# A change to a kernel

A Trainium2 kernel in raw Bass. Each change is traced through the code before it is run; then its result is given, and at the end why.

## The inputs

From the reference program:

~~~python
kernel_name = 'mk_cond_resid_d2_seqx_r2_ee6db1'
~~~

The reference program's inputs, by name, type and shape:

~~~text
x: float32 [32, 128, 512]
cond_64: float32 [32, 64]
fside_16xSxS_0: float32 [16, 128, 128]
mask_BxS_bk0: bool [32, 128]
L0_cond_wt: float32 [8, 512]
L0_cond_wg: float32 [8, 64]
L0_cond_w_gate: float32 [8, 512, 256]
L0_cond_w_up: float32 [8, 512, 256]
L0_cond_w_down: float32 [8, 256, 512]
L0_cond_sw_gate: float32 [512, 512]
L0_cond_sw_up: float32 [512, 512]
L0_cond_sw_down: float32 [512, 512]
L1_cond_g_in: float32 [512]
L1_cond_null_attn_bias: float32 [16]
L1_cond_Wq: float32 [512, 1024]
L1_cond_Wkv: float32 [512, 128]
L1_cond_Wo: float32 [1024, 512]
L1_cond_g_out: float32 [512]
~~~

## The kernel

This version passes the check below. Parts that the changes do not touch are left out, as marked.

~~~python
from contextlib import ExitStack
import concourse.bass as bass
from concourse import mybir
ALU = mybir.AluOpType
ACT = mybir.ActivationFunctionType
AX = mybir.AxisListType
F32 = mybir.dt.float32
F32R = mybir.dt.float32r
BF16 = mybir.dt.bfloat16
I32 = mybir.dt.int32
U8 = mybir.dt.uint8
P = 128
NEG = -1.0e38
# ... lines 14 to 16 left out
def since(eng, sem, count):
    if isinstance(count, int) and count <= 0:
        return
    eng.wait_ge(sem, count)
# ... lines 21 to 28 left out
def split3(pe, out, stat, mov, start, stop):
    (sh, sl), (mh, ml) = stat, mov
    pe.matmul(out, sh, mh, start=start, stop=False)
    pe.matmul(out, sh, ml, start=False, stop=False)
    return pe.matmul(out, sl, mh, start=False, stop=stop)
def moe_attention(nc, x, cond, fside, mask, wt, wg, w_gate, w_up, w_down, sw_gate, sw_up, sw_down,
                  g_in, null_bias, wq, wkv, wo, g_out, out):
    NB, S, H = x.shape
    E, _, M = w_gate.shape
    G = cond.shape[1]
# ... lines 39 to 44 stand in the diff
    MAXT = NT // P
    EARLY = 12
    AHEAD = NB - 2 * EARLY
# ... lines 48 to 53 stand in the diff
    ctx = ExitStack()
    arena = ctx.enter_context(nc.sbuf_tensor("arena", [P, (end - base) // 32 * 32 - 64], U8))
    cursor = {}
    def region(name, at):
        cursor[name] = [at, at]
    def sb(where, name, shape, dt):
        size = {F32: 4, F32R: 4, I32: 4, BF16: 2, U8: 1}[dt]
        for d in shape[1:]:
            size *= d
        t = nc.alloc_sbuf_tensor_at(name, shape, dt, offset=cursor[where][1])
        cursor[where][1] += (size + 31) // 32 * 32
        assert cursor[where][1] <= end, (name, cursor[where][1] - end)
        return t
# ... lines 67 to 71 left out
    region("shared", base + EXPERT_BYTES)
    region("work", base + EXPERT_BYTES + SHARED_BYTES)
    region("route", base + EXPERT_BYTES + SHARED_BYTES + WORK_BYTES)
    region("tiny", base + EXPERT_BYTES + SHARED_BYTES + WORK_BYTES + ROUTE_BYTES)
    region("attn_a", cursor["experts"][0])
# ... lines 77 to 99 stand in the diff
    ones_f = sb("route", "ones_f", [NB, P], F32)
    tok = sb("tiny", "tok", [P, NB], F32)
    rank8 = sb("route", "rank8", [P, E], F32)
    steps128 = sb("route", "steps128", [P, MAXT - 1], F32)
    slots = sb("route", "slots", [P, NSLOT], F32)
    zeros = sb("tiny", "zeros", [P, P], F32)
    wt_row = sb("route", "wt_row", [E, H], F32)
    wg_row = sb("route", "wg_row", [E, G], F32)
    cond_row = sb("route", "cond_row", [NB, G], F32)
    wtT = sb("route", "wtT", [P, KC, E], F32)
    wgT = sb("route", "wgT", [G, E], F32)
    condT = sb("route", "condT", [G, NB], F32)
    glog = sb("route", "glog", [NB, E], F32)
    gdiag = sb("route", "gdiag", [NB, NB, E], F32)
    r = {k: sb("route", "r_" + k, [P, NB, E], F32) for k in ("logit", "oh1", "oh2", "a", "b")}
    picks = sb("route", "picks", [P, NB, E], BF16)
    c = {k: sb("tiny", "c_" + k, [P, NB], F32) for k in ("max1", "max2", "t", "sum", "w1", "w2", "p")}
    small = {k: sb("route", "s_" + k, [P, E], F32) for k in ("n", "tiles", "ends", "base", "z")}
    many = sb("route", "many", [P, E, MAXT - 1], F32)
# ... lines 119 to 127 stand in the diff
    NH = null_bias.shape[0]
    D = G
    QC = NH * D // P
    KW = 2 * D + D + NH
    woh, wol = (sb("attn_a", f"wo_{half}", [P, QC, H], F32R) for half in "hl")
# ... lines 133 to 140 left out
    wq_raw = sb("wq_raw", "wq_raw", [P, 2, NH * D], F32)
    vzh, vzl = (sb("attn_w", f"vz_{half}", [P, 4, 4, D], F32R) for half in "hl")
# ... lines 143 to 147 left out
    kzh, kzl = (sb("attn_b", f"kz_{half}", [P, 2, 2, 2, P], F32R) for half in "hl")
# ... lines 149 to 153 left out
    bias = sb("attn_c", "bias", [P, NH, P], F32)
    null_tmp = sb("prep", "null_tmp", [P, NH * D], F32)
    gout = sb("attn_c", "gout", [P, H], F32)
    wox = sb("attn_c", "wox", [P, H], F32R)
    ident_b = sb("tiny", "ident_b", [P, P], BF16)
    mask_in = sb("prep", "mask_in", [NB, P // 4], I32)
    mneg = sb("tiny", "mneg", [P, P], BF16)
    gin = sb("prep", "gin", [P, KC], F32)
    gin8 = sb("prep", "gin8", [P, KC], F32)
    nkb = sb("prep", "nkb", [P, D], F32)
    nvc = sb("tiny", "nvc", [P, 1], F32)
    nbb = sb("tiny", "nbb", [P, NH], F32)
    SEL = 3 * 32
    region("nvsel", cursor["attn_b"][0] + 16 * 1024)
    nvsel = sb("nvsel", "nvsel", [P, QC * SEL], F32)
    wnull = sb("prep", "wnull", [P, KC, NH], F32)
    wkv_raw = sb("prep", "wkv_raw", [P, KC, 2 * D], F32)
    nln = sb("tiny", "nln", [P, 4, NH], F32)
    a16 = {k: sb("tiny", "a_" + k, [P, NH], F32) for k in ("max", "negm", "shift", "sum", "p0", "tot", "rs")}
    p0pad = sb("attn_w", "p0pad", [P, P], F32)
    p0T = sb("attn_w", "p0T", [P, P], F32R)
    ln = {k: sb("tiny", "ln_" + k, [P, n], F32) for k, n in (("st", 6), ("mv", 2), ("ve", 1), ("rs", 1))}
    fl = {k: sb("tiny", "fl_" + k, [P, n], F32) for k, n in (("st", 6), ("mv", 2), ("ve", 1), ("rs", 1))}
    half_neg = sb("tiny", "half_neg", [P, 1], F32)
    eps = sb("tiny", "eps", [P, 1], F32)
    spare = sb("tiny", "spare", [1, 6], F32)
    cur_y = sb("tiny", "cur_y", [P, 4, 2], I32)
    assert cursor["attn_c"][1] <= cursor["tiny"][0] and cursor["prep"][1] <= prep_end
    x1_dram = nc.dram_tensor("x1_dram", (NT, H), F32, kind="Internal").ap()
    ps = [ctx.enter_context(nc.psum_tensor(f"bank{j}", [P, 512], F32)) for j in range(8)]
    T_, H_, L_, D_ = ps[0], ps[1], ps[2], ps[3]
    GB, UB = ps[4:6], ps[6:8]
    names = {}
    def sem(name):
        names[name] = ctx.enter_context(nc.semaphore(name))
        return names[name]
    consts = sem("consts_written")
    small_in = sem("small_inputs_in")
    raw_in = [sem(f"shared_raw_in{j}") for j in range(3)]
# ... lines 193 to 198 stand in the diff
    raw_ok, lg = sem("early_xT_copied"), sem("early_logits_done")
    route_v, picks_ok, ranks_ok = sem("route_step"), sem("picks_ready"), sem("ranks_done")
# ... lines 201 to 206 left out
    sg, lk, hd = sem("gate_scaled"), sem("leaky_done"), sem("hidden_done")
    ht, hhi, hlo = sem("h_turned"), sem("hT_high"), sem("hT_low")
# ... lines 209 to 220 stand in the diff
    null_s, wn_ok = sem("null_step"), sem("null_weights_ready")
    wk_hi, wk_lo = sem("wk_high"), sem("wk_low")
# ... lines 223 to 237 left out
    def at(i, s, d):
        return i + (s + d) // 4, (s + d) % 4
# ... lines 240 to 242 left out
    ORDER = (("x", "v", "k", "q0", "q1", "p0"), ("x", "v", "q2", "q3", "p0"))
    def event(i, s, what):
# ... lines 245 to 247 left out
        done = [(t, w) for t in range(4) for w in ORDER[t % 2] if 4 * i + t + ahead.get(w, 2) < NB]
        return FIRST + 22 * i + done.index((s, what))
    def bank_of(i, s, what):
        return event(i if isinstance(i, int) else 0, s, what) % 2
# ... lines 252 to 258 stand in the diff
        sp.wait_ge(wk_lo, KC)
        sp.dma_start(gout[:], g_out.rearrange("(a h) -> a h", a=1).to_broadcast([P, H])).then_inc(wo_in, 16)
        def load_mix(i, s):
# ... lines 262 to 266 left out
            sp.dma_start(x1[:, par, :], mix_dram[bass.ts(b, P), :]).then_inc(z_in[par], 16)
        def store_x1(i, s):
# ... lines 269 to 272 left out
            sp.dma_start(x1_dram[bass.ts(b, P), :], x1[:, par, :]).then_inc(x1_out[par], 16)
        def load_resid(i, s):
# ... lines 275 to 277 left out
            sp.dma_start(resid[:, par, :], x1_dram[bass.ts(b, P), :]).then_inc(rb_in[par], 16)
        def store_out(i, s):
# ... lines 280 to 283 left out
            sp.dma_start(out[bass.ds(b, 1)].rearrange("a s h -> (a s) h"), ob[:, par, :]).then_inc(o_out[par], 16)
        load_mix(0, 0)
        load_mix(0, 1)
# ... lines 287 to 292 stand in the diff
        for s in range(2, 4):
            store_x1(0, s)
        def slot(i, s):
            load_mix(*at(i, s, 4))
            load_resid(i, s)
            store_x1(*at(i, s, 4))
            store_out(*at(i, s, -1))
        quads(sp, NB, slot)
        store_out(NB // 4 - 1, 3)
# ... lines 302 to 317 stand in the diff
        pl.wait_ge(edn, NSLOT)
        pl.wait_ge(eyc, NSLOT)
        for j in range(2):
            pl.wait_ge(ys_out[j], 16 * (NSLOT // 2))
        def gather(i, s):
# ... lines 323 to 325 left out
            if isinstance(b, int) and b >= 2 or not isinstance(b, int):
# ... lines 327 to 330 left out
                else:
                    pl.wait_ge(pj, event(*at(i, s, -5), "x") + 1)
# ... lines 333 to 346 left out
        def normal(i, s, hf):
# ... lines 348 to 350 left out
            pl.tensor_tensor(prob[:, hs, :], prob[:, hs, :],
                             a16["rs"][:, hs].unsqueeze(2).to_broadcast([P, NH // 2, P]), ALU.mult).then_inc(norm_ok, 1)
        def finish(i, s):
# ... lines 354 to 357 left out
            pl.tensor_tensor(fl["ve"][:], fl["mv"][:, 1:2], eps[:], ALU.add).then_inc(f_ve, 1)
# ... lines 359 to 361 left out
            pl.tensor_tensor(ob[:, par, :], ob[:, par, :], gout[:], ALU.mult).then_inc(f_g, 1)
            pl.wait_ge(f_g, b + 1)
            pl.wait_ge(rb_in[par], 8 * (b - par) + 16)
# ... lines 365 to 377 stand in the diff
            scale_in(*at(i, s, 4))
            normal(i, s, 1)
            finish(*at(i, s, -1))
        quads(pl, NB, slot)
        finish(NB // 4 - 1, 3)
    def wq_high(act, k):
# ... lines 384 to 386 left out
        act.wait_ge(wq_in[k % 2], 16 * (k // 2 + 1))
        act.activation(wqh[:, k, :], wq_raw[:, k % 2, :], ACT.Copy, scale=gin8[:, k:k + 1]).then_inc(wq_hi, 1)
# ... lines 389 to 391 left out
        act.wait_ge(null_s, 2 * k + 2)
        act.activation(wkh[:, k, 3 * D:KW], wnull[:, k, :], ACT.Copy).then_inc(wk_hi, 1)
# ... lines 394 to 420 left out
    SB = ps[0:4]
    OB = ps[4:6]
# ... lines 423 to 427 left out
    def evacuate(eng, kind):
        mine, done = (pj_hi, pj) if kind == "h" else (pj_lo, pj_hi)
# ... lines 430 to 437 left out
        def v(i, s, m, par):
# ... lines 439 to 441 left out
            if kind == "l":
                ins = eng.scalar_tensor_tensor(nln[:, s, :], src[:, D:D + NH], -1.0, nbb[:], ALU.mult, ALU.subtract)
            ins.then_inc(mine, 1)
        def k(i, s, m, par):
            src, q = bank(m, par), (s // 2) % 2
            for j in range(2):
                rows = slice(j * D, (j + 1) * D)
# ... lines 449 to 451 left out
        def q(i, s, m, par, c):
            src, pr = bank(m, par), (s // 2) % 2
            halves(eng, kind, qTh[:, pr, 2 * c:2 * c + 2, :], qTl[:, pr, 2 * c:2 * c + 2, :],
                   src[:].rearrange("p (c n) -> p c n", c=2)).then_inc(mine, 1)
        def p0(i, s, m, par):
            src, rows = bank(m, par), slice(0, P) if kind == "h" else slice(32, 64)
            halves(eng, kind, p0T[rows, :], p0T[rows, :], src[rows, 0:P]).then_inc(mine, 1)
# ... lines 459 to 465 stand in the diff
            act.wait_ge(shift_ok, 2 * b + hf + 1)
            for h in range(hf * NH // 2, (hf + 1) * NH // 2):
                if h % (NH // 2) == NH // 4:
# ... lines 469 to 473 left out
        def pv(i, s):
# ... lines 475 to 477 left out
            for m in range(2):
# ... lines 479 to 482 left out
                act.activation(oTh[:, cs, :], OB[m][:].rearrange("p (c n) -> p c n", c=QC // 2), ACT.Copy).then_inc(pv_hi, 1)
        def turned(i, s):
            b = 4 * i + s
            for n in range(4):
                act.wait_ge(pt_d, 4 * b + n + 1)
                since(act, pv_d, 2 * b)
                act.activation(pTh[:, 4 * n:4 * n + 4, :], SB[n][:].rearrange("p (h n) -> p h n", h=4), ACT.Copy).then_inc(pt_hi, 1)
        def split_wo(n):
# ... lines 491 to 493 left out
            cs = slice(2 * (n - 3), 2 * (n - 2))
# ... lines 495 to 501 stand in the diff
            exps(i, s, 0)
            projections(i, s, "v", v=v)
            pv(*at(i, s, -1))
# ... lines 505 to 525 left out
    def projections(i, s, which, **make):
        for what in ORDER[s % 2]:
            kind = what[0]
# ... lines 529 to 536 left out
    def attention_vector(dve):
# ... lines 538 to 612 left out
        def out_norm(i, s):
# ... lines 614 to 618 left out
            dve.tensor_scalar(ob[:, par, :], OB[0][:], fl["mv"][:, 0:1], fl["rs"][:, 0:1],
                              ALU.subtract, ALU.mult).then_inc(f_n, 1)
# ... lines 621 to 624 left out
                   SB[n][:].rearrange("p (h n) -> p h n", h=4)).then_inc(pt_lo, 1)
# ... lines 626 to 632 stand in the diff
            if n >= 3:
                dve.wait_ge(wo_hi, n - 2)
                cs = slice(2 * (n - 3), 2 * (n - 2))
# ... lines 636 to 641 stand in the diff
            scores(i, s, 0)
# ... lines 643 to 663 left out
    def attention_tensor(pe):
# ... lines 665 to 667 left out
        def x(i, s, m, par):
# ... lines 669 to 671 left out
            for kk in range(KC):
                mm = pe.transpose(dst[:, kk * P:(kk + 1) * P], y1[:, j, kk * P:(kk + 1) * P], ident[:])
            mm.then_inc(pj, 1)
        def v(i, s, m, par):
# ... lines 676 to 678 left out
            for kk in range(KC):
                mm = split3(pe, dst[:, 0:D + NH], (xnh[:, q_, kk, cols], xnl[:, q_, kk, cols]),
                            (wkh[:, kk, 2 * D:KW], wkl[:, kk, 2 * D:KW]), kk == 0, kk == KC - 1)
            mm.then_inc(pj, 1)
        def columns(dst, w, q_):
            for kk in range(KC):
                mm = split3(pe, dst, (w[0][:, kk, :], w[1][:, kk, :]), (xnh[:, q_, kk, :], xnl[:, q_, kk, :]),
# ... lines 686 to 690 left out
        def q(i, s, m, par, cc):
            dst = bank(m, par)
            for j in range(2):
                cols = slice((2 * cc + j) * P, (2 * cc + j + 1) * P)
                mm = columns(dst[:, j * 2 * P:(j + 1) * 2 * P], (wqh[:, :, cols], wql[:, :, cols]), (s // 2) % 2)
            mm.then_inc(pj, 1)
        def scores(i, s):
# ... lines 698 to 705 left out
            for n in range(4):
# ... lines 707 to 709 left out
                for cc in (2 * n, 2 * n + 1):
                    mm = split3(pe, SB[n][:, (cc % 2) * 2 * P:(cc % 2 + 1) * 2 * P],
# ... lines 712 to 715 left out
        def turn_probs(i, s):
            b = 4 * i + s
            for n in range(4):
                if n % 2 == 0:
                    pe.wait_ge(norm_ok, 2 * b + n // 2 + 1)
                for h in range(4 * n, 4 * n + 4):
                    mm = pe.transpose(SB[n][:, (h % 4) * P:(h % 4 + 1) * P], prob[:, h, :], ident[:])
# ... lines 723 to 727 left out
        def pv(i, s):
# ... lines 729 to 731 left out
            for m in range(2):
# ... lines 733 to 736 left out
                for j in range(2):
                    hs = slice(8 * m + j, 8 * m + 8, 2)
                    mm = split3(pe, OB[m][:], (vzh[:, s, 2 * j:2 * j + 2, :].rearrange("p a d -> p (a d)"),
# ... lines 740 to 742 left out
        def out_projection(i, s):
# ... lines 744 to 753 left out
            pe.matmul(OB[0][:], p0T[:], wox[:], start=False, stop=True).then_inc(wo_d, 1)
        pe.wait_ge(wq_lo, KC)
# ... lines 756 to 760 left out
        for cc in range(QC):
            mm = pe.matmul(SB[0][0:SEL, :], nvsel[:, cc * SEL:(cc + 1) * SEL], wo_raw[:, cc, :],
                           start=(cc == 0), stop=(cc == QC - 1))
        mm.then_inc(nvw_done, 1)
        def slot(i, s):
            scores(i, s)
            projections(i, s, "x", x=x)
            pv(*at(i, s, -1))
            projections(i, s, "vkq", v=v, k=k, q=q)
            out_projection(*at(i, s, -1))
            turn_probs(i, s)
# ... lines 772 to 777 stand in the diff
        with eng.Fori(1, EARLY // 4) as i:
# ... lines 779 to 790 left out
    def _(pl):
        pl.memset(ident[:], 0.0).then_inc(consts, 1)
        pl.memset(below[:], 1.0).then_inc(consts, 1)
# ... lines 794 to 799 stand in the diff
        pl.affine_select(out=below[:], in_=below[:], compare_op=ALU.is_gt, fill=0.0, base=0,
                         pattern=[[1, P]], channel_multiplier=-1).then_inc(consts, 1)
        exact = dict(allow_small_or_imprecise_dtypes=True)
        pl.iota(tok[:], pattern=[[P, NB]], base=0, channel_multiplier=1, **exact).then_inc(consts, 1)
        pl.iota(rank8[:], pattern=[[-1, E]], base=E, channel_multiplier=0, **exact).then_inc(consts, 1)
        pl.iota(steps128[:], pattern=[[P, MAXT - 1]], base=P, channel_multiplier=0, **exact).then_inc(consts, 1)
        pl.iota(slots[:], pattern=[[1, NSLOT]], base=0, channel_multiplier=0, **exact).then_inc(consts, 1)
# ... lines 807 to 820 left out
        def gather(i, s):
# ... lines 822 to 832 left out
            pl.indirect_dma_start(xb[:, s, :], None, x_flat,
                                  bass.IndirectOffsetOnAxis(ap=cur_idx[:, s, :], axis=0)).then_inc(gath[s], 16)
# ... lines 835 to 837 left out
    def _(sp):
# ... lines 839 to 841 left out
        def load_late(m):
            since(sp, et, m - 1)
            sp.dma_start(xe[:, m % 2, :], x[EARLY + m]).then_inc(xe_in[m % 2], 16)
# ... lines 845 to 848 left out
        for m in range(2, AHEAD + 2):
# ... lines 850 to 855 stand in the diff
            sp.dma_start(mix_dram[bass.ts(t, P), :], mixb[:, s % 2, :]).then_inc(mix_out[s % 2], 16)
            if not (isinstance(i, int) and i == NB // 4 - 1):
                sp.dma_start(xb[:, s, :], x[bass.ds(t + 4, 1)].rearrange("a s h -> (a s) h")).then_inc(x_in[s], 16)
        for t in range(EARLY):
# ... lines 860 to 868 stand in the diff
                for q in range(4):
                    sp.wait_ge(scat[q], 2 * 16 * NB // 4)
# ... lines 871 to 877 stand in the diff
                sp.dma_start(nvc[j * D:(j + 1) * D, :], cond[1:2, :].rearrange("a d -> d a")).then_inc(a_small, 16)
        sp.dma_start(nkb[:], cond[0:1, :].to_broadcast([P, D])).then_inc(a_small, 16)
        sp.dma_start(nbb[:], null_bias.rearrange("(a h) -> a h", a=1).to_broadcast([P, NH])).then_inc(a_small, 16)
        sp.dma_start(mask_in[:], mask).then_inc(a_small, 16)
# ... lines 882 to 903 stand in the diff
        attention_sync(sp)
    @block.scalar
    def _(act):
        for j, w in enumerate((sw_gate, sw_up, sw_down)):
            act.dma_start(raw[j][:], w.rearrange("(k p) n -> p k n", p=P)).then_inc(raw_in[j], 16)
        def late_copy(m, bank, buf, read):
            act.wait_ge(et, m + 1)
            since(act, elg, read)
            act.activation(xT0[:, buf], bank[:].rearrange("p (k n) -> p k n", k=KC), ACT.Copy).then_inc(ec, 1)
        for m in range(AHEAD):
            late_copy(m, (T_, D_)[m % 2], m % 2, m - 1)
            if m % 2 and m // 2 < 3:
                act.wait_ge(raw_in[m // 2], 16)
                act.activation(sh_w[m // 2][0][:], raw[m // 2][:], ACT.Copy).then_inc(sh_hi, 1)
        def xhigh(n, par):
            since(act, xt, n + 1)
            since(act, ud, n - 1)
            act.activation(xTh[:, par], T_[:].rearrange("p (k n) -> p k n", k=KC), ACT.Copy).then_inc(xhi, 1)
        def raw_copy(n):
# ... lines 923 to 928 stand in the diff
            if early:
# ... lines 930 to 935 stand in the diff
            if early:
                late_copy(AHEAD + n, T_, 1, AHEAD + n)
# ... lines 938 to 943 stand in the diff
            since(act, ht, n + 1)
            since(act, dd, n)
# ... lines 946 to 956 stand in the diff
                act.activation(c["t"][:], c["p"][:], ACT.Exp).then_inc(exp_ok, 1)
# ... lines 958 to 962 left out
        hhigh(NB - 1)
# ... lines 964 to 970 stand in the diff
                excopy(n + 1, 1 - par)
# ... lines 972 to 978 stand in the diff
            since(act, edn, n + 1)
            if isinstance(n, int) and n < 2:
                act.wait_ge(mix_out[par], 16 * (NB // 2))
            else:
                act.wait_ge(ys_out[par], 8 * (n - par))
            act.activation(yb[:, par, :], UB[par][:], ACT.Copy).then_inc(eyc, 1)
        excopy(0, 0)
        for s in range(4):
            step2(0, s)
        for k in range(KC):
# ... lines 989 to 998 stand in the diff
        dve.wait_ge(prep_t, 1)
# ... lines 1000 to 1002 left out
        count = [0]
        def link(ins):
            ins.then_inc(route_v, 1)
            count[0] += 1
            dve.wait_ge(route_v, count[0])
# ... lines 1008 to 1012 left out
        dve.wait_ge(consts, N_CONST)
# ... lines 1014 to 1045 left out
        def hlow(n):
# ... lines 1047 to 1049 left out
            dve.tensor_tensor(hTl[:], H_[:].rearrange("p (k n) -> p k n", k=KC), hTh[:].bitcast(F32),
                              ALU.subtract).then_inc(hlo, 1)
        def leaky(n, par):
            since(dve, sg, n + 1)
            dve.tensor_tensor(act_h[:, par, :], act_h[:, par, :], GB[par][:], ALU.max).then_inc(lk, 1)
        def hidden(n, par):
            since(dve, ud, n + 1)
            since(dve, lk, n + 1)
            dve.tensor_tensor(act_h[:, par, :], act_h[:, par, :], UB[par][:], ALU.mult).then_inc(hd, 1)
        def mix(n, par, slot):
            if isinstance(n, int) and n < 0:
                return
            since(dve, dd, n + 1)
# ... lines 1063 to 1076 stand in the diff
            link(dve.reciprocal(c["sum"][:], c["sum"][:]))
            link(dve.tensor_tensor(c["w2"][:], c["t"][:], c["sum"][:], ALU.mult))
            link(dve.scalar_tensor_tensor(c["p"][:], c["sum"][:], TINY, c["w2"][:], ALU.add, ALU.add))
            link(dve.reciprocal(c["p"][:], c["p"][:]))
# ... lines 1081 to 1095 left out
            link(dve.tensor_tensor_scan(small["ends"][:], small["tiles"][:], small["z"][:], 0.0, ALU.add, ALU.add))
            link(dve.tensor_tensor(small["base"][:], small["ends"][:], small["tiles"][:], ALU.subtract))
            link(dve.tensor_scalar(small["base"][:], small["base"][:], float(P), None, ALU.mult))
        def slots_of_tokens():
            link(dve.tensor_tensor(tb, tb, ta, ALU.subtract))
            link(dve.tensor_tensor(ta, tb, over_t(small["base"][:]), ALU.add))
            link(dve.tensor_tensor(tb, ta, L_[:, 0:NB * E].rearrange("p (t e) -> p t e", e=E), ALU.add))
            for k, oh in enumerate((oh1, oh2)):
# ... lines 1104 to 1108 left out
                else:
                    link(step)
# ... lines 1111 to 1118 stand in the diff
            if t == EARLY:
                first_pick()
            if t == EARLY + 1:
# ... lines 1122 to 1127 left out
            if t == NB - 2:
                dve.wait_ge(ids_T, 1)
                dve.tensor_copy(idx[:], L_[:, 0:NSLOT]).then_inc(idx_ok, 1)
        shared_steps(dve, step1, after1)
# ... lines 1132 to 1150 stand in the diff
            with dve.Fori(1 + 4 * k, 5 + 4 * k) as i:
                for s in range(4):
                    step2(i, s)
# ... lines 1154 to 1160 stand in the diff
        pe.wait_ge(consts, N_CONST)
        pe.wait_ge(small_in, 16 * N_SMALL)
# ... lines 1163 to 1167 left out
        def late_turn(m, par, bank):
            pe.wait_ge(xe_in[par], 8 * (m - par) + 16)
            for k in range(KC):
                mm = pe.transpose(bank[:, k * P:(k + 1) * P], xe[:, par, k * P:(k + 1) * P], ident[:])
            mm.then_inc(et, 1)
        def logits(t, buf, done):
            o = L_[:, bass.ds(t * E, E)]
            for k in range(KC):
                mm = pe.matmul(o, xT0[:, buf, k, :], wtT[:, k, :], start=(k == 0), stop=(k == KC - 1))
            mm.then_inc(done, 1)
# ... lines 1178 to 1191 left out
        def turn(i, s, early):
# ... lines 1193 to 1200 left out
            for k in range(KC):
                mm = pe.transpose(T_[:, k * P:(k + 1) * P], xb[:, s, k * P:(k + 1) * P], ident[:])
            mm.then_inc(xt, 1)
        def turn_h(n, par):
# ... lines 1205 to 1208 left out
            for k in range(KC):
                mm = pe.transpose(H_[:, k * P:(k + 1) * P], act_h[:, par, k * P:(k + 1) * P], ident[:])
            mm.then_inc(ht, 1)
        def project(bank, par, w):
            for k in range(KC):
                mm = split3(pe, bank[:], (xTh[:, par, k], xTl[:, par, k]), (w[0][:, k], w[1][:, k]),
                            k == 0, k == KC - 1)
            return mm
        def down(n):
# ... lines 1218 to 1221 left out
            for k in range(KC):
                mm = split3(pe, D_[:], (hTh[:, k], hTl[:, k]), (sh_w[2][0][:, k], sh_w[2][1][:, k]),
# ... lines 1224 to 1246 left out
        def after1(t):
# ... lines 1248 to 1252 left out
            if t == NB - 2:
                pe.wait_ge(ids_row_in, 16)
                pe.transpose(L_[:, 0:NSLOT], id_row[:], ident[0:NSLOT, 0:NSLOT]).then_inc(ids_T, 1)
# ... lines 1256 to 1258 left out
        def eturn(i, s):
# ... lines 1260 to 1262 left out
            for k in range(KC):
                mm = pe.transpose(T_[:, k * P:(k + 1) * P], xb[:, s, k * P:(k + 1) * P], ident[:])
            mm.then_inc(ext, 1)
        def eturn_h(n, par):
            if isinstance(n, int) and n < 0:
                return
            since(pe, ehd, n + 1)
            since(pe, ehc, n)
# ... lines 1271 to 1305 stand in the diff
        turn_h(NB - 1, (NB - 1) % 2)
        down(NB - 1)
# ... lines 1308 to 1318 left out
def kernel(x, cond_64, fside_16xSxS_0, mask_BxS_bk0, L0_cond_wt, L0_cond_wg, L0_cond_w_gate, L0_cond_w_up,
# ... lines 1320 to 1331 left out
    ins = [nc.dram_tensor(f"in_{name}_dram", a.shape, mybir.dt.from_np(a.dtype), kind="ExternalInput").ap()
# ... lines 1333 to 1338 left out
~~~

## The check

Each version is built for the chip and then run in the instruction-level simulator with its race detector on. The run must end, and the outputs must be finite and agree with the reference within bounds. A version can fail by a data race, a semaphore race, a deadlock, NaN or inf, wrong values, a read of memory that it has not written, or a refusal by the build. The simulator fills memory that was never written with NaN and refuses most reads of bytes that still belong to an earlier tile.

## Change 1, to the kernel above

~~~diff
--- before.py
+++ after.py
@@ -39,6 +39,8 @@
     SM = sw_gate.shape[1]
     KC = H // P
     MC = M // P
+    ROW = 2 * M
+    assert H == ROW
     NT = NB * S
     NSLOT = 2 * NT // P + E
     NSLOT = (NSLOT + 3) // 4 * 4
@@ -48,6 +50,8 @@
     x_flat = x.rearrange("b s h -> (b s) h")
     mix_dram = nc.dram_tensor("mix_dram", (NT, H), F32, kind="Internal").ap()
     ids_dram = nc.dram_tensor("ids_dram", (NSLOT * P, 1), F32, kind="Internal").ap()
+    PAIRS = E * (KC + MC) // 2
+    lo_dram = nc.dram_tensor("lo_dram", (PAIRS, P, 2 * ROW), F32, kind="Internal").ap()
     ys_dram = nc.dram_tensor("ys_dram", (NSLOT * P, H), F32, kind="Internal").ap()
     base = (nc.sbuf_base + 31) // 32 * 32
     end = nc.sbuf_usable_end
@@ -77,23 +81,28 @@
     region("attn_w", cursor["shared"][0])
     region("attn_b", cursor["work"][0])
     region("attn_c", cursor["route"][0])
-    wgu = sb("experts", "wgu", [P, E, KC, 2 * M], F32)
-    wdn = sb("experts", "wdn", [P, E, MC, H], F32)
+    ex_w = sb("experts", "ex_w", [P, E, KC + MC, ROW], F32R)
     raw = [sb("stage", f"raw{j}", [P, KC, SM], F32) for j in range(3)]
     sh_w = [[sb("shared", f"sw{j}{half}", [P, KC, SM], F32R) for half in "hl"] for j in range(3)]
     xb = sb("work", "xb", [P, 4, H], F32)
-    xT0 = sb("work", "xT0", [P, 2, KC, P], F32)
-    region("prep", cursor["work"][1])
     xTh = sb("work", "xTh", [P, 2, KC, P], F32R)
     xTl = sb("work", "xTl", [P, 2, KC, P], F32R)
+    region("prep", cursor["work"][1])
     act_h = sb("work", "act_h", [P, 2, SM], F32)
     hTh = sb("work", "hTh", [P, KC, P], F32R)
     hTl = sb("work", "hTl", [P, KC, P], F32R)
     prep_end = cursor["work"][1]
     mixb = sb("work", "mixb", [P, 2, H], F32)
     eact = sb("work", "eact", [P, 2, M], F32)
-    ehT = sb("work", "ehT", [P, 2, MC, P], F32)
+    ehTh = sb("work", "ehTh", [P, MC, P], F32R)
+    ehTl = sb("work", "ehTl", [P, MC, P], F32R)
+    region("ex_lo", cursor["work"][1])
+    ex_lo = sb("ex_lo", "ex_lo", [P, 2, KC + MC, ROW], F32R)
+    xT0 = sb("work", "xT0", [P, 2, KC, P], F32)
     xe = sb("work", "xe", [P, 2, H], F32)
+    region("split", cursor["route"][0])
+    ex_high = sb("split", "ex_high", [P, 2 * ROW], F32R)
+    ex_low = sb("split", "ex_low", [P, 2, 2 * ROW], F32R)
     ident = sb("tiny", "ident", [P, P], F32)
     below = sb("route", "below", [P, P], BF16)
     ones_b = sb("route", "ones_b", [P, P], BF16)
@@ -119,9 +128,13 @@
     per_slot = sb("route", "per_slot", [P, NSLOT, E - 1], F32)
     pos = sb("tiny", "pos", [P, NB, 2], I32)
     e_of_slot = sb("tiny", "e_of_slot", [P, 4 + NSLOT], I32)
+    low_of_slot = sb("tiny", "low_of_slot", [P, 4 + NSLOT], I32)
+    tile_ends = sb("tiny", "tile_ends", [P, E], I32)
+    signs = sb("tiny", "signs", [P, E - 1], F32)
     cur_pos = sb("tiny", "cur_pos", [P, 4, 2], I32)
     cur_tok = sb("tiny", "cur_tok", [P, 4, 1], F32)
-    id_row = sb("tiny", "id_row", [NSLOT, P], F32)
+    region("id_row", cursor["ex_lo"][1])
+    id_row = sb("id_row", "id_row", [NSLOT, P], F32)
     idx = sb("tiny", "idx", [P, NSLOT], I32)
     cur_idx = sb("tiny", "cur_idx", [P, 4, 1], I32)
     yb = mixb
@@ -193,6 +206,9 @@
     sh_hi, sh_lo = sem("shared_high_split"), sem("shared_low_split")
     prep_t, prep_c = sem("router_weights_turned"), sem("router_weights_copied")
     experts_in = sem("expert_weights_in")
+    wh, wl, wc = sem("expert_high_made"), sem("expert_low_made"), sem("expert_high_buffer_free")
+    low_out = [sem(f"expert_low_stored{s}") for s in range(2)]
+    low_in = sem("expert_low_in")
     x_in = [sem(f"x_tile_in{s}") for s in range(4)]
     xe_in = [sem(f"late_tile_in{s}") for s in range(2)]
     et, ec, elg = sem("late_turned"), sem("late_copied"), sem("late_logits_done")
@@ -209,12 +225,13 @@
     mixed = sem("mix_ready")
     mix_out = [sem(f"mix_stored{s}") for s in range(2)]
     gath = [sem(f"gathered{s}") for s in range(4)]
-    ext, exc = sem("e_x_turned"), sem("e_xT_copied")
+    ext, exh, exc = sem("e_x_turned"), sem("e_xT_high"), sem("e_xT_low")
     egu, esg, elk, ehd = sem("e_gate_up_done"), sem("e_gate_scaled"), sem("e_leaky_done"), sem("e_hidden_done")
-    eht, ehc, edn, eyc = sem("e_h_turned"), sem("e_hT_copied"), sem("e_down_done"), sem("e_y_copied")
+    eht, ehh, ehc, edn, eyc = sem("e_h_turned"), sem("e_hT_high"), sem("e_hT_low"), sem("e_down_done"), sem("e_y_copied")
     ys_out = [sem(f"ys_stored{s}") for s in range(2)]
-    N_FILLS, N_CONST = 5, 11
+    N_FILLS, N_CONST = 7, 13
     N_SMALL = 3
+    bias_ok = sem("bias_masked")
     a_small, bias_in, wq_in, wo_in = sem("attn_small_in"), sem("bias_in"), [sem("wq_in0"), sem("wq_in1")], sem("wo_in")
     a_const, g8_ok = sem("attn_consts"), sem("gain_scaled")
     wq_hi, wq_lo = sem("wq_high"), sem("wq_low")
@@ -252,7 +269,7 @@
     def wait_apart(eng, sem, count, word):
         eng.wait_ge(sem, count)
         eng.memset(spare[:, word:word + 1], 0.0)
-    N_ASMALL = 7
+    N_ASMALL, N_ACONST = 7, 9
     def attention_sync(sp):
         sp.wait_ge(edn, NSLOT)
         sp.wait_ge(null_s, 2 * KC)
@@ -287,6 +304,7 @@
         for j in range(2):
             sp.wait_ge(y_in[j], 32)
         sp.dma_start(wo_raw[:], wo.rearrange("(c p) n -> p c n", p=P)).then_inc(wo_in, 16)
+        sp.dma_start(bias[:], fside.rearrange("h i j -> i h j")).then_inc(bias_in, 16)
         for s in range(2):
             store_x1(0, s)
             load_mix(0, s + 2)
@@ -302,16 +320,13 @@
         for j in range(2):
             sp.wait_ge(o_out[j], 16 * (NB // 2))
     def attention_gpsimd(pl):
-        pl.wait_ge(bias_in, 16)
-        pl.affine_select(out=bias[:], in_=bias[:], compare_op=ALU.is_ge, fill=NEG, base=0,
-                         pattern=[[0, NH], [-1, P]], channel_multiplier=1).then_inc(a_const, 1)
         pl.memset(half_neg[:], -0.5).then_inc(a_const, 1)
         pl.memset(eps[:], EPS).then_inc(a_const, 1)
         pl.tensor_copy(ident_b[:], ident[:]).then_inc(a_const, 1)
         pl.wait_ge(wq_lo, KC)
         pl.wait_ge(wk_lo, KC)
         pl.wait_ge(null_s, 2 * KC)
-        for z in (vzh, vzl, wox, p0pad):
+        for z in (vzh, vzl, p0pad):
             pl.memset(z[:].bitcast(F32), 0.0).then_inc(a_const, 1)
         pl.tensor_copy(cur_y[:], pos[:, 0:4, :])
         pl.drain()
@@ -365,13 +380,16 @@
             pl.tensor_tensor(ob[:, par, :], ob[:, par, :], resid[:, par, :], ALU.add).then_inc(f_o, 1)
         for s in range(2):
             gather(0, s)
-        for z in (kzh, kzl):
+        for z in (kzh, kzl, wox):
             pl.memset(z[:].bitcast(F32), 0.0).then_inc(a_const, 1)
-        pl.wait_ge(a_const, 10)
+        pl.wait_ge(a_const, N_ACONST)
         for s in range(4):
             scale_in(0, s)
             if s < 2:
                 gather(0, s + 2)
+        pl.wait_ge(bias_in, 16)
+        pl.affine_select(out=bias[:], in_=bias[:], compare_op=ALU.is_ge, fill=NEG, base=0,
+                         pattern=[[0, NH], [-1, P]], channel_multiplier=1).then_inc(bias_ok, 1)
         def slot(i, s):
             gather(*at(i, s, 4))
             normal(i, s, 0)
@@ -459,7 +477,7 @@
         return x, v, k, q, p0
     def attention_scalar(act):
         act.wait_ge(edn, NSLOT)
-        act.wait_ge(a_const, 10)
+        act.wait_ge(a_const, N_ACONST)
         x, v, k, q, p0 = evacuate(act, "h")
         def exps(i, s, hf, halfway=lambda: None):
             b = 4 * i + s
@@ -495,7 +513,7 @@
             act.activation(woh[:, cs, :], wo_raw[:, cs, :], ACT.Copy).then_inc(wo_hi, 1)
         first(x, v, k, q, split_wo)
         act.wait_ge(nvw_done, 1)
-        act.wait_ge(a_const, 10)
+        act.wait_ge(a_const, N_ACONST)
         act.activation(wox[0:SEL, :], SB[0][0:SEL, :], ACT.Copy).then_inc(wox_hi, 1)
         def slot(i, s):
             projections(i, s, "x", x=x)
@@ -626,7 +644,7 @@
         for s in range(2):
             norm_in(0, s)
             norm_apply(0, s)
-        dve.wait_ge(a_const, 10)
+        dve.wait_ge(a_const, N_ACONST)
         def between(n):
             if n < 4:
                 (norm_apply if n % 2 else norm_in)(0, 2 + n // 2)
@@ -636,6 +654,7 @@
                 dve.tensor_tensor(wol[:, cs, :], wo_raw[:, cs, :], woh[:, cs, :].bitcast(F32),
                                   ALU.subtract).then_inc(wo_lo, 1)
         first(x, v, k, q, between)
+        dve.wait_ge(bias_ok, 1)
         dve.wait_ge(wox_hi, 1)
         dve.tensor_tensor(wox[64:SEL, :], SB[0][64:SEL, :], wox[64:SEL, :].bitcast(F32), ALU.subtract).then_inc(wox_lo, 1)
         def slot(i, s):
@@ -772,6 +791,10 @@
         quads(pe, NB, slot)
         pv(NB // 4 - 1, 3)
         out_projection(NB // 4 - 1, 3)
+    assert PAIRS == 2 * (NB - 4 - EARLY - 4)
+    ex_rows = ex_w[:].rearrange("p e (a b) n -> p (e a) (b n)", b=2)
+    def pair(i, s, u):
+        return 8 * (i - (EARLY // 4 + 1)) + 2 * s + u
     def shared_steps(eng, step, after=lambda t: None):
         for s in range(4):
             step(0, s, True)
@@ -794,6 +817,8 @@
         pl.memset(ones_b[:], 1.0).then_inc(consts, 1)
         pl.memset(ones_f[:], 1.0).then_inc(consts, 1)
         pl.memset(zeros[:], 0.0).then_inc(consts, 1)
+        pl.memset(signs[:, 0:E - 1:2], 1.0).then_inc(consts, 1)
+        pl.memset(signs[:, 1:E - 1:2], -1.0).then_inc(consts, 1)
         pl.wait_ge(consts, N_FILLS)
         pl.affine_select(out=ident[:], in_=ident[:], compare_op=ALU.not_equal, fill=1.0, base=0,
                          pattern=[[-1, P]], channel_multiplier=1).then_inc(consts, 1)
@@ -850,6 +875,10 @@
             load_late(m)
         sp.wait_ge(consts, N_CONST)
         sp.dma_start(ids_dram.rearrange("(a b) o -> a (b o)", b=P), zeros[0:NSLOT, :]).then_inc(ids_zero, 16)
+        def load_low(e):
+            n = PAIRS // E
+            sp.dma_start(ex_lo[:, e % 2].bitcast(F32).rearrange("p (a b) n -> p a (b n)", b=2),
+                         lo_dram[n * e:n * (e + 1)].rearrange("a p n -> p a n")).then_inc(low_in, 16)
         def store_mix(i, s):
             t = 4 * i + s
             sp.wait_ge(mixed, t + 1)
@@ -860,9 +889,18 @@
             store_mix(t // 4, t % 4)
             if AHEAD + 2 + t < NB - EARLY:
                 load_late(AHEAD + 2 + t)
-        with sp.Fori(EARLY // 4, NB // 4 - 1) as i:
+        for s in range(4):
+            store_mix(EARLY // 4, s)
+        with sp.Fori(EARLY // 4 + 1, NB // 4 - 1) as i:
             for s in range(4):
+                for u in range(2):
+                    q = pair(i, s, u)
+                    sp.wait_ge(wl, q + 1)
+                    sp.dma_start(lo_dram[bass.ds(q, 1)].rearrange("a p n -> (a p) n"), ex_low[:, u, :].bitcast(F32)).then_inc(low_out[u], 16)
                 store_mix(i, s)
+        for u in range(2):
+            sp.wait_ge(low_out[u], 16 * PAIRS // 2)
+        load_low(0)
         for s in range(4):
             store_mix(NB // 4 - 1, s)
             if s == 0:
@@ -871,7 +909,6 @@
                 sp.dma_start(id_row[:], ids_dram.rearrange("(a b) o -> a (b o)", b=P)).then_inc(ids_row_in, 16)
         sp.wait_ge(idx_ok, 1)
         sp.wait_ge(dd, NB)
-        sp.dma_start(bias[:], fside.rearrange("h i j -> i h j")).then_inc(bias_in, 16)
         with nc.allow_non_contiguous_dma(reason="columns of a few hundred elements"):
             sp.dma_start(gin[:], g_in.rearrange("(k p) -> p k", p=P)).then_inc(a_small, 16)
             for j in range(2):
@@ -882,22 +919,14 @@
         sp.dma_start(wkv_raw[:], wkv.rearrange("(k p) n -> p k n", p=P)).then_inc(a_small, 16)
         for k in range(2):
             sp.dma_start(wq_raw[:, k, :], wq[k * P:(k + 1) * P, :]).then_inc(wq_in[k], 16)
-        def store_y(i, s):
-            n = 4 * i + s
-            sp.wait_ge(eyc, n + 1)
-            sp.dma_start(ys_dram[bass.ts(n, P), :], yb[:, s % 2, :]).then_inc(ys_out[s % 2], 16)
-        for s in range(4):
-            store_y(0, s)
-        for k in range(KC):
-            with sp.Fori(1 + 4 * k, 5 + 4 * k) as i:
-                for s in range(4):
-                    store_y(i, s)
-            if k < 2:
-                sp.wait_ge(wq_hi, k + 1)
-                sp.wait_ge(null_s, 2 * (k + 1))
-                sp.dma_start(wq_raw[:, k, :], wq[(k + 2) * P:(k + 3) * P, :]).then_inc(wq_in[k], 16)
-        for s in range(4):
-            store_y(NSLOT // 4 - 1, s)
+        for e in range(1, E):
+            sp.wait_ge(low_in, 16 * e)
+            if e >= 2:
+                done = sp.value_load(tile_ends[0:1, e - 2:e - 1], min_val=1, max_val=NSLOT)
+                sp.wait_ge(edn, done)
+            else:
+                sp.wait_ge(wc, PAIRS + 1)
+            load_low(e)
         for s in range(2):
             sp.wait_ge(mix_out[s], 16 * (NB // 2))
             sp.wait_ge(ys_out[s], 16 * (NSLOT // 2))
@@ -923,6 +952,13 @@
             since(act, xt, n + 1)
             since(act, lg, n)
             act.activation(xT0[:, 0], T_[:].rearrange("p (k n) -> p k n", k=KC), ACT.Copy).then_inc(raw_ok, 1)
+        def split_high(i, s, u):
+            if isinstance(i, int):
+                return
+            q = pair(i, s, u)
+            act.wait_ge(wc, q + 1)
+            act.activation(ex_high[:], ex_rows[:, bass.ds(q, 1), :].bitcast(F32).rearrange("p a n -> p (a n)"),
+                           ACT.Copy).then_inc(wh, 1)
         def step1(i, s, early):
             n, par = 4 * i + s, s % 2
             last = isinstance(i, int) and n == NB - 1
@@ -930,6 +966,8 @@
                 raw_copy(n + 1)
             if not last:
                 xhigh(n + 1, 1 - par)
+            if not early:
+                split_high(i, s, 0)
             since(act, gd, n + 1)
             since(act, ht, n - 1)
             act.activation(act_h[:, par, :], GB[par][:], ACT.Copy, scale=LEAK).then_inc(sg, 1)
@@ -938,6 +976,8 @@
                 if isinstance(i, int):
                     load_expert(n)
             hhigh(n - 1)
+            if not early:
+                split_high(i, s, 1)
         def hhigh(n):
             if isinstance(n, int) and n < 0:
                 return
@@ -946,11 +986,15 @@
             act.activation(hTh[:], H_[:].rearrange("p (k n) -> p k n", k=KC), ACT.Copy).then_inc(hhi, 1)
         def load_expert(e):
             for j, w in enumerate((w_gate, w_up)):
-                act.dma_start(wgu[:, e, :, j * M:(j + 1) * M], w[e].rearrange("(k p) m -> p k m", p=P)).then_inc(experts_in, 16)
-            act.dma_start(wdn[:, e], w_down[e].rearrange("(k p) n -> p k n", p=P)).then_inc(experts_in, 16)
+                act.dma_start(ex_w[:, e, 0:KC, j * M:(j + 1) * M].bitcast(F32),
+                              w[e].rearrange("(k p) m -> p k m", p=P)).then_inc(experts_in, 16)
+            act.dma_start(ex_w[:, e, KC:, :].bitcast(F32), w_down[e].rearrange("(k p) n -> p k n", p=P)).then_inc(experts_in, 16)
         def after1(t):
-            if t < EARLY + 4:
-                load_expert(4 + t - EARLY)
+            if t < EARLY + 2:
+                load_expert(4 + 2 * (t - EARLY))
+                load_expert(5 + 2 * (t - EARLY))
+            if t == EARLY + 3:
+                act.wait_ge(experts_in, 16 * 3 * E)
             if t == EARLY + 2:
                 act.wait_ge(soft_ok, 1)
                 act.activation(r["a"][:], r["b"][:], ACT.Exp).then_inc(exp_ok, 1)
@@ -964,7 +1008,7 @@
         def excopy(n, par):
             since(act, ext, n + 1)
             since(act, egu, n - 1)
-            act.activation(xT0[:, par], T_[:].rearrange("p (k n) -> p k n", k=KC), ACT.Copy).then_inc(exc, 1)
+            act.activation(xTh[:, par], T_[:].rearrange("p (k n) -> p k n", k=KC), ACT.Copy).then_inc(exh, 1)
         def step2(i, s):
             n, par = 4 * i + s, s % 2
             if not (isinstance(i, int) and n == NSLOT - 1):
@@ -972,7 +1016,20 @@
             since(act, egu, n + 1)
             since(act, eht, n - 1)
             act.activation(eact[:, par, :], GB[par][:, 0:M], ACT.Copy, scale=LEAK).then_inc(esg, 1)
+            ehhigh(n - 1)
             ycopy(n - 1, 1 - par)
+            store_y(n - 2, par)
+        def ehhigh(n):
+            if isinstance(n, int) and n < 0:
+                return
+            since(act, eht, n + 1)
+            since(act, edn, n)
+            act.activation(ehTh[:], H_[:, 0:M].rearrange("p (k n) -> p k n", k=MC), ACT.Copy).then_inc(ehh, 1)
+        def store_y(n, par):
+            if isinstance(n, int) and n < 0:
+                return
+            since(act, eyc, n + 1)
+            act.dma_start(ys_dram[bass.ts(n, P), :], yb[:, par, :]).then_inc(ys_out[par], 16)
         def ycopy(n, par):
             if isinstance(n, int) and n < 0:
                 return
@@ -989,10 +1046,16 @@
             with act.Fori(1 + 4 * k, 5 + 4 * k) as i:
                 for s in range(4):
                     step2(i, s)
+            if k == 1 or k == 2:
+                act.wait_ge(wq_lo, k)
+                act.dma_start(wq_raw[:, k - 1, :], wq[(k + 1) * P:(k + 2) * P, :]).then_inc(wq_in[k - 1], 16)
             wq_high(act, k)
         for s in range(4):
             step2(NSLOT // 4 - 1, s)
+        ehhigh(NSLOT - 1)
         ycopy(NSLOT - 1, (NSLOT - 1) % 2)
+        store_y(NSLOT - 2, NSLOT % 2)
+        store_y(NSLOT - 1, (NSLOT - 1) % 2)
         attention_scalar(act)
     @block.vector
     def _(dve):
@@ -1063,14 +1126,32 @@
             if not (isinstance(n, int) and n < 2):
                 dve.wait_ge(mix_out[par], 8 * (n - par))
             dve.tensor_tensor(mixb[:, par, :], xb[:, slot, :], D_[:], ALU.add).then_inc(mixed, 1)
+        def split_low(i, s, u):
+            if isinstance(i, int):
+                return
+            q = pair(i, s, u)
+            rows = ex_rows[:, bass.ds(q, 1), :].rearrange("p a n -> p (a n)")
+            dve.wait_ge(wh, q + 1)
+            dve.tensor_tensor(ex_low[:, u, :], rows.bitcast(F32), ex_high[:].bitcast(F32), ALU.subtract).then_inc(wl, 1)
+            dve.tensor_copy(rows, ex_high[:]).then_inc(wc, 1)
+        def low_stored(i, s, u):
+            if not isinstance(i, int):
+                dve.wait_ge(low_out[u], 8 * (pair(i, s, u) - u) + 16)
         def step1(i, s, early):
             n, par = 4 * i + s, s % 2
             if not (isinstance(i, int) and n == NB - 1):
                 xlow(n + 1, 1 - par)
+            if not early:
+                split_low(i, s, 0)
             leaky(n, par)
             hlow(n - 1)
             hidden(n, par)
+            if not early:
+                low_stored(i, s, 0)
+                split_low(i, s, 1)
             mix(n - 1, 1 - par, (s + 3) % 4)
+            if not early:
+                low_stored(i, s, 1)
         def weights_of_tokens():
             dve.wait_ge(exp_ok, 2)
             link(dve.tensor_reduce(c["sum"][:], ta, AX.X, ALU.add))
@@ -1111,8 +1192,12 @@
             link(dve.tensor_tensor(per_slot[:], slots[:].unsqueeze(2).to_broadcast([P, NSLOT, E - 1]),
                                    small["ends"][:, 0:E - 1].unsqueeze(1).to_broadcast([P, NSLOT, E - 1]), ALU.is_ge))
             link(dve.tensor_reduce(many_flat, per_slot[:], AX.X, ALU.add))
-            dve.tensor_copy(e_of_slot[:, 4:], many_flat).then_inc(route_v, 1)
-            count[0] += 1
+            link(dve.tensor_copy(e_of_slot[:, 4:], many_flat))
+            link(dve.tensor_tensor(per_slot[:], per_slot[:], signs[:].unsqueeze(1).to_broadcast([P, NSLOT, E - 1]), ALU.mult))
+            link(dve.tensor_reduce(many_flat, per_slot[:], AX.X, ALU.add))
+            link(dve.tensor_copy(low_of_slot[:, 4:], many_flat))
+            link(dve.tensor_copy(tile_ends[:], small["ends"][:]))
+            dve.memset(spare[:, 5:6], 0.0).then_inc(wc, 1)
         many_flat = many[:].rearrange("p a b -> p (a b)")[:, 0:NSLOT]
         xlow(0, 0)
         def after1(t):
@@ -1132,19 +1217,27 @@
         hlow(NB - 1)
         mix(NB - 1, (NB - 1) % 2, 3)
         names["route_total"] = count[0]
-        def ehcopy(n, par):
+        def exlow(n, par):
+            since(dve, exh, n + 1)
+            since(dve, egu, n - 1)
+            dve.tensor_tensor(xTl[:, par], T_[:].rearrange("p (k n) -> p k n", k=KC), xTh[:, par].bitcast(F32),
+                              ALU.subtract).then_inc(exc, 1)
+        def ehlow(n):
             if isinstance(n, int) and n < 0:
                 return
-            since(dve, eht, n + 1)
-            since(dve, edn, n - 1)
-            dve.tensor_copy(ehT[:, par], H_[:, 0:M].rearrange("p (k n) -> p k n", k=MC)).then_inc(ehc, 1)
+            since(dve, ehh, n + 1)
+            dve.tensor_tensor(ehTl[:], H_[:, 0:M].rearrange("p (k n) -> p k n", k=MC), ehTh[:].bitcast(F32),
+                              ALU.subtract).then_inc(ehc, 1)
         def step2(i, s):
             n, par = 4 * i + s, s % 2
-            ehcopy(n - 1, 1 - par)
+            if not (isinstance(i, int) and n == NSLOT - 1):
+                exlow(n + 1, 1 - par)
+            ehlow(n - 1)
             since(dve, esg, n + 1)
             dve.tensor_tensor(eact[:, par, :], eact[:, par, :], GB[par][:, 0:M], ALU.max).then_inc(elk, 1)
             since(dve, elk, n + 1)
             dve.tensor_tensor(eact[:, par, :], eact[:, par, :], GB[par][:, M:2 * M], ALU.mult).then_inc(ehd, 1)
+        exlow(0, 0)
         for s in range(4):
             step2(0, s)
         for k in range(KC):
@@ -1154,7 +1247,7 @@
             wq_low(dve, k)
         for s in range(4):
             step2(NSLOT // 4 - 1, s)
-        ehcopy(NSLOT - 1, (NSLOT - 1) % 2)
+        ehlow(NSLOT - 1)
         attention_vector(dve)
     @block.tensor
     def _(pe):
@@ -1271,35 +1364,38 @@
             for k in range(MC):
                 mm = pe.transpose(H_[:, k * P:(k + 1) * P], eact[:, par, k * P:(k + 1) * P], ident[:])
             mm.then_inc(eht, 1)
-        def edown(n, par, e):
+        def halves_of(tile, row):
+            return (ex_w[:, bass.ds(tile[0], 1), row, :].rearrange("p a n -> p (a n)"),
+                    ex_lo[:, bass.ds(tile[1], 1), row, :].rearrange("p a n -> p (a n)"))
+        def edown(n, par, tile):
             if isinstance(n, int) and n < 0:
                 return
             since(pe, ehc, n + 1)
             since(pe, eyc, n - 1)
             for k in range(MC):
-                mm = pe.matmul(UB[par][:], ehT[:, par, k], wdn[:, bass.ds(e, 1), k, :].rearrange("p a n -> p (a n)"),
-                               start=(k == 0), stop=(k == MC - 1))
+                mm = split3(pe, UB[par][:], (ehTh[:, k], ehTl[:, k]), halves_of(tile, KC + k), k == 0, k == MC - 1)
             mm.then_inc(edn, 1)
         def expert(n):
-            return pe.value_load(e_of_slot[0:1, bass.ds(4 + n, 1)], min_val=0, max_val=E - 1)
-        def step2(i, s, e_prev):
+            return (pe.value_load(e_of_slot[0:1, bass.ds(4 + n, 1)], min_val=0, max_val=E - 1),
+                    pe.value_load(low_of_slot[0:1, bass.ds(4 + n, 1)], min_val=0, max_val=1))
+        def step2(i, s, before):
             n, par = 4 * i + s, s % 2
             if not (isinstance(i, int) and n == NSLOT - 1):
                 eturn(i + (s == 3), (s + 1) % 4)
-            e = expert(n)
+            tile = expert(n)
             if s == 0 and not (isinstance(i, int) and i == 0):
-                e_prev = expert(n - 1)
+                before = expert(n - 1)
             since(pe, exc, n + 1)
             since(pe, ehd, n - 1)
+            pe.wait_ge(low_in, 16 * (tile[0] + 1))
             for k in range(KC):
                 if k == KC // 2:
                     eturn_h(n - 1, 1 - par)
-                mm = pe.matmul(GB[par][:], xT0[:, par, k], wgu[:, bass.ds(e, 1), k, :].rearrange("p a n -> p (a n)"),
-                               start=(k == 0), stop=(k == KC - 1))
+                mm = split3(pe, GB[par][:], (xTh[:, par, k], xTl[:, par, k]), halves_of(tile, k), k == 0, k == KC - 1)
             mm.then_inc(egu, 1)
-            edown(n - 1, 1 - par, e_prev)
-            return e
-        pe.wait_ge(experts_in, 16 * 3 * E)
+            edown(n - 1, 1 - par, before)
+            return tile
+        pe.wait_ge(wc, PAIRS + 1)
         pe.wait_ge(route_v, names["route_total"])
         pe.wait_ge(xlo, NB)
         eturn(0, 0)
~~~

### Trace

1. The diff in order.
 - Sizes: `ROW = 2 * M`, `assert H == ROW`, `PAIRS`, `lo_dram`.
 - SBUF: `ex_w` (F32R) replaces `wgu`/`wdn`. `xT0` moves, and `prep` starts after `xTl`. `ehTh`/`ehTl` replace `ehT`. New regions are `ex_lo`, `split` (`ex_high`, `ex_low`) and `id_row`. New `tiny` tiles are `low_of_slot`, `tile_ends`, `signs`.
 - Semaphores: `wh, wl, wc`, `low_out[2]`, `low_in`, `exh`, `ehh`, `bias_ok`. `N_FILLS` goes 5 to 7, `N_CONST` 11 to 13, and `N_ACONST` is 9.
 - Attention: the `bias` load and mask move later; the `wox` fill moves after the first gathers.
 - Sync: low-half stores join the mix stores, `load_low` is added, and `store_y` leaves.
 - Scalar: `split_high`, two expert loads per step, `ehhigh`, `store_y`, `wq_raw` reloads.
 - Vector: `split_low`, `low_stored`, parity table, `exlow`, `ehlow`.
 - Tensor: `split3` in the expert phase, with `low_in` waits.

2. Sizes. H fits one bank per row and `H == ROW`, so H=512 gives M=256, KC=4, MC=2. `PAIRS = 3E` and `assert PAIRS == 2 * (NB - 4 - EARLY - 4)` with EARLY=12 agree for E=8, NB=32: both 24. NSLOT is 72, matching the four loops of 4 trips between the first and last group. `pair(4,0,0)=0` and `pair(6,3,1)=23`. The index range closes.

3. Constants. Two memsets of `signs` are added before `wait_ge(consts, N_FILLS)`, so 5+2=7 and 11+2=13. For `a_const`, one affine_select now increments `bias_ok` instead, so 10-1=9: `half_neg`, `eps`, `ident_b`, three of the first z loop, three of the second. These counts close.

4. Tables. `signs` alternates +1, -1, so the sum over the first e comparisons is e mod 2, which is the buffer number of `ex_lo[:, e % 2]`. Each new DVE operation on the tables goes through `link`, so in-place `per_slot` and reused `many_flat` are waited for. `tile_ends` is linked before `dve.memset(spare[:, 5:6], 0.0).then_inc(wc, 1)`, and SP waits `wc >= PAIRS + 1` before its first `value_load`. Closed.

5. Expert loads and first split. `after1` at t=15 has `act.wait_ge(experts_in, 16 * 3 * E)`, before trip i=4. For q=0, ACT waits `wc >= 1`, writes `ex_high`, and increments `wh`. DVE waits `wh >= 1`, writes `ex_low[:, 0]` (`wl`=1), then copies `ex_high` over the rows (`wc`=2). The ACT and DVE handshake closes by itself, provided the table code runs before step 16; its call site is left out.

6. The store handshake. Question: can SP issue the store that DVE waits for?
 SP order: `for s in range(4): store_mix(EARLY // 4, s)`, i.e. t=12..15, then `Fori(4, 7)` with, per s, two low stores and afterwards `store_mix(i, s)`. `store_mix` begins `sp.wait_ge(mixed, t + 1)`.
 So before the first low store, SP must see `mixed >= 16`.

7. Who makes `mixed` 16? `mix` increments it once per tile, from `mix(0)`. It is called as `mix(n - 1, 1 - par, (s + 3) % 4)` inside `step1(n)`, with one last call after the loop. Hence `mix(15)` runs in DVE `step1` for n=16, i=4, s=0.

8. DVE order for n=16, where i is the loop register and `early` is false: `xlow(17)`, `split_low(4,0,0)`, `leaky(16)`, `hlow(15)`, `hidden(16)`, `low_stored(4,0,0)`, `split_low(4,0,1)`, `mix(15)`, `low_stored(4,0,1)`.
 `low_stored` is `dve.wait_ge(low_out[u], 8 * (pair(i, s, u) - u) + 16)`. For u=0, pair=0, that is 8*0+16 = 16.
 The first 16 of `low_out[0]` comes only from SP's store of pair 0 itself. It does not name an earlier store.

9. Values at that point: `mixed`=15 (mix(14) ran in step 15), `wl`=1, `low_out[0]`=0. SP sits in `store_mix(3, 3)` waiting for `mixed >= 16`. DVE sits in `low_stored(4,0,0)` waiting for `low_out[0] >= 16`. DVE cannot reach `mix(15)`, and SP cannot reach the pair-0 store. The cycle is closed.

10. Could anything else break it? `mixed` has one increment site, the tensor_tensor in `mix`. `low_out` has one, the `lo_dram` store in the SP loop. Both engines execute their streams in order; the Trainium skill describes each engine as having its own instruction stream and program counter, synchronised only through semaphores, so SP does not skip a wait to issue a later DMA. The part of `shared_steps` that gives the i ranges is partly left out, but `pair` subtracts `EARLY // 4 + 1` and `split_low` returns for integer i, which with SP's range puts the first split at i=4, n=16. Even at a middle trip the same cycle stands: SP's `store_mix(n-1)` precedes the stores of n, and `mix(n-1)` follows `low_stored(n, 0)`.

11. Remaining places, briefly.
 - `load_low` keeps one DMA in flight: `sp.wait_ge(low_in, 16 * e)` precedes load e. Reuse of buffer e%2 waits for `edn` at the end of expert e-2.
 - `ex_low` and `ex_high` lie over `route`; the last `ex_high` read precedes `mix(26)` on DVE, and SP passes `store_mix(6,3)` (mixed 28) before `load_low(0)`, so that order holds.
 - `store_y(n-2)` on ACT: `ycopy(3)` in step 4 needs `ys_out[1] >= 16`, and store 1 was issued in step 3. Closed.
 - `ehTh` is single-buffered: `ehhigh(n)` waits `edn >= n`, and `ehlow` follows `ehh`. Closed.
 - `prep` holds 4096+128+32+32+256+256+2048 = 6848 bytes, within the 8192 of `act_h`, `hTh`, `hTl`. Closed.
 - `EXPERT_BYTES`, `WORK_BYTES` and the place of `stage` are left out, so their totals are not formed.

12. Weighing. The wait cycle between SP and DVE at n=16 is certain on every schedule and comes before any `ex_lo` load or expert tile. The forecast is a hang: SP on `mixed >= 16`, DVE on `low_out[0] >= 16`, the other engines stopping behind them.

Verdict before the run: it deadlocks (chance of passing: 4 in 100).

### Result

The version failed with a data race.

~~~text
RaceCondition: Single-core race (core 0)
WRITE(ex_w_49) without proper synchronization with prior op READ(ex_w_49) which is DVE instruction #147, but this WRITE is only synchronized with DVE instructions through #145.
Prior Instruction I-3516 : DVE TensorTensor out=[dt.float32r@ex_low_73_set:[[2048, 128], [1, 1024]]] in=[dt.float32@ex_w_49_set:R[DVE_tmp_3521][[24576, 128], [1, 1024]], dt.float32@ex_high_72_set:[[1024, 128], [1, 1024]]] op=AluOpType.subtract  update:S[expert_low_made]++1
Current Instruction I-3523 : DVE TensorCopy out=[dt.float32r@ex_w_49_set:R[DVE_tmp_3521][[24576, 128], [1, 1024]]] in=[dt.float32r@ex_high_72_set:[[1024, 128], [1, 1024]]]  update:S[expert_high_buffer_free]++1
~~~

## Trying a fix

The prior instruction I-3516 is the DVE subtraction in `split_low`, which reads `rows` in `ex_w` and increments `wl`. The current instruction I-3523 is the next line, `dve.tensor_copy(rows, ex_high[:])`, which overwrites those rows. The change put no wait between them, so the WRITE is ordered only through DVE #145, not #147. Step 5 called this handshake closed. The subtraction for pair q makes `wl` q + 1, so DVE must wait for that count before copying. The cycle of steps 6 to 9 lies behind it: SP needs `mixed` 16 before storing pair 0, while DVE needs that store before `mix(15)`. SP must store the low halves of step n before mix n - 1, the order in which DVE makes them.

~~~diff
--- before.py
+++ after.py
@@ -890,5 +890,5 @@
             if AHEAD + 2 + t < NB - EARLY:
                 load_late(AHEAD + 2 + t)
-        for s in range(4):
+        for s in range(3):
             store_mix(EARLY // 4, s)
         with sp.Fori(EARLY // 4 + 1, NB // 4 - 1) as i:
@@ -898,5 +898,6 @@
                     sp.wait_ge(wl, q + 1)
                     sp.dma_start(lo_dram[bass.ds(q, 1)].rearrange("a p n -> (a p) n"), ex_low[:, u, :].bitcast(F32)).then_inc(low_out[u], 16)
-                store_mix(i, s)
+                store_mix(*at(i, s, -1))
+        store_mix(NB // 4 - 2, 3)
         for u in range(2):
             sp.wait_ge(low_out[u], 16 * PAIRS // 2)
@@ -1134,4 +1135,5 @@
             dve.wait_ge(wh, q + 1)
             dve.tensor_tensor(ex_low[:, u, :], rows.bitcast(F32), ex_high[:].bitcast(F32), ALU.subtract).then_inc(wl, 1)
+            dve.wait_ge(wl, q + 1)
             dve.tensor_copy(rows, ex_high[:]).then_inc(wc, 1)
         def low_stored(i, s, u):
~~~

The new wait completes the read before the copy. SP now stores mixes 12 to 14 first, then 15 to 26 inside the loop and 27 after it. All 32 mixes are still stored once, and `load_low(0)` still follows `mixed` 28. No space is added. Left-out lines or overlaid regions may hide another fault, but the printed order favours a pass. Chance of passing: 69 in 100.

The patched version passed the check.

The run confirms that the patched version ends without a reported race and with outputs in bounds; it was not run on a chip. The wait cures the race, and the moved mix stores take away the cycle of steps 6 to 9, though no run tested either hunk alone. The split and the stored low halves stay.

## Why change 1 failed

The rule that decides, from the message, is that a Vector compute instruction that overwrites bytes with another tensor's data, as this copy does, also needs a wait or an explicit drain, before it, that covers the completion of an earlier Vector compute instruction's read of the same bytes. Before the change nothing rewrote the expert weights in place: `wgu` and `wdn` were loaded and then only read by the printed lines. `wl` is raised only by the subtraction, once per pair, so the added wait is real ordering.

The second rule is that an engine may not wait for a store that the storing engine issues only after a count which the waiting engine raises later.

For the chip the race is unclear. The Trainium skill's Vector page measures a same-engine read after a write as unsafe without a wait, and says that a next instruction that is not held starts earlier. Here the order is the other one, a write after a read, and nothing was run on a chip.

The trace in hindsight. Step 5 fell short. Its "The ACT and DVE handshake closes by itself" holds between the two engines, but it checked only that crossing and assumed that two neighbouring Vector instructions on `rows` need nothing. The printed code shows the contrary habit: `hidden` has `since(dve, lk, n + 1)` after `leaky` on the same engine, and `link` waits after each routing step.

Step 12's forecast of a hang missed the reported failure: it weighed a hang and left the race out. On DVE the `split_low(4,0,0)` pair comes before `low_stored(4,0,0)`, so the race is met before the wait of steps 6 to 9.

Steps 6 to 9 hold on a recount, with the trips of `shared_steps`, which are partly left out, inferred from `pair` and the SP loop. That cycle was not run, since the race stopped the version first. The patched version lacks it: `range(3)` and `store_mix(*at(i, s, -1))` place the pair stores before the store that needs `mix(n - 1)`, and `store_mix(NB // 4 - 2, 3)` takes the remaining tile.

To carry over. When a change adds a write after an instruction on the same engine that reads the same bytes, look for an explicit drain between the two, or for a wait that covers the reader's completion, whether through its own increment or through one ordered after it. Place it in the engine's order before ranking a later hang as first.
